# A change to a kernel

A Trainium2 kernel in raw Bass. Each change is traced through the code before it is run; then its result is given, and at the end why.

## The inputs

The reference program's inputs, by name, type and shape:

~~~text
x: float32 [64, 64, 128]
ctx_1024: float32 [64, 64, 128]
mask_BxS2_fk1: float32 [64, 64]
mask_BxS2_ik0: int32 [64, 64]
L0_xattn_Wq: float32 [128, 1024]
L0_xattn_Wk: float32 [128, 1024]
L0_xattn_Wv: float32 [128, 1024]
L0_xattn_Wo: float32 [1024, 128]
L0_ffn_rW1: float32 [128, 512]
L0_ffn_rb1: float32 [512]
L0_ffn_rW2: float32 [512, 512]
L0_ffn_rb2: float32 [512]
L0_ffn_rW3: float32 [512, 8]
L0_ffn_rb3: float32 [8]
L0_ffn_eW1: float32 [8, 128, 512]
L0_ffn_eb1: float32 [8, 512]
L0_ffn_eW2: float32 [8, 512, 128]
L0_ffn_eb2: float32 [8, 128]
L1_xattn_q_w: float32 [128, 128]
L1_xattn_q_b: float32 [128]
L1_xattn_k_w: float32 [128, 128]
L1_xattn_k_b: float32 [128]
L1_xattn_v_w: float32 [128, 128]
L1_xattn_v_b: float32 [128]
L1_ffn_kernel: bfloat16 [128, 128]
L1_ffn_input_scale: float32 [1]
L1_ffn_kernel_scale: float32 [1]
L1_ffn_bias: bfloat16 [128]
L2_xattn_Wq: float32 [128, 128]
L2_xattn_bq: float32 [128]
L2_xattn_Wk: float32 [128, 128]
L2_xattn_bk: float32 [128]
L2_xattn_Wv: float32 [128, 128]
L2_xattn_bv: float32 [128]
L2_xattn_Wo: float32 [128, 128]
L2_xattn_bo: float32 [128]
L2_ffn_router_w: float32 [8, 128]
L2_ffn_w1: float32 [8, 512, 128]
L2_ffn_b1: float32 [8, 512]
L2_ffn_w2: float32 [8, 128, 512]
L2_ffn_b2: float32 [8, 128]
L3_xattn_q_w: float32 [128, 128]
L3_xattn_q_b: float32 [128]
L3_xattn_k_w: float32 [128, 128]
L3_xattn_k_b: float32 [128]
L3_xattn_v_w: float32 [128, 128]
L3_xattn_v_b: float32 [128]
L3_xattn_o_w: float32 [128, 128]
L3_xattn_o_b: float32 [128]
L3_ffn_router_w: float32 [8, 128]
L3_ffn_experts_bias: float32 [8]
L3_ffn_w1: float32 [8, 128, 256]
L3_ffn_w3: float32 [8, 128, 256]
L3_ffn_w2: float32 [8, 256, 128]
L3_ffn_sw1: float32 [1, 128, 256]
L3_ffn_sw3: float32 [1, 128, 256]
L3_ffn_sw2: float32 [1, 256, 128]
~~~

## The kernel

This version passes the check below. Parts that the changes do not touch are left out, as marked.

~~~python
import itertools
from contextlib import ExitStack
import numpy as np
import concourse.bass as bass
from concourse import mybir
F32 = mybir.dt.float32
F32R = mybir.dt.float32r
BF16 = mybir.dt.bfloat16
U32 = mybir.dt.uint32
I32 = mybir.dt.int32
ALU = mybir.AluOpType
ACT = mybir.ActivationFunctionType
AX = mybir.AxisListType.X
P = 128
# ... lines 15 to 23 left out
UTOK = UNIT * P
EXPERTS = 8
# ... lines 26 to 73 left out
    def inside(self, n):
        return self.i is not None or 0 <= self.off < n
# ... lines 76 to 86 left out
    at = u.at(k, c)
# ... lines 88 to 94 left out
        self.bank = [self.banks[:, 512 * n:512 * n + 512] for n in range(8)]
# ... lines 96 to 128 left out
NEWTON_STEPS = 3
# ... lines 130 to 157 left out
    for _ in range(NEWTON_STEPS):
# ... lines 159 to 170 left out
def some_links(links, count):
    for _ in itertools.islice(links, count):
        pass
def norm_scale(core, dve, tiles):
    some_links(norm_links(core, dve, tiles), NORM_LINKS)
def normalize(core, u, out, rstd, sem, k=1, c=0):
    at = u.at(k, c)
    one = slice(at, at + 1) if isinstance(at, int) else bass.ds(at, 1)
    ins = core.nc.vector.tensor_scalar(out, tile_of(core.x, u, k, c), core.mean[:, one], rstd[:, one],
                                       ALU.subtract, ALU.mult)
    if sem is not None:
        ins.then_inc(sem, 1)
def allocate(core, names, stack=None):
    for group in names:
        core.groups[group] = GROUPS[group]
        core.loaded[group] = core.sem("loaded_" + group)
        core.loads[group] = DMA_INC * len(GROUPS[group])
# ... lines 188 to 191 left out
        for name, _, _ in GROUPS[group]:
# ... lines 193 to 195 left out
        for name, shape, _ in GROUPS[group]:
# ... lines 197 to 208 left out
    part = X_PIECES[n]
# ... lines 210 to 216 left out
        ins = core.nc.vector.bn_stats(core.stats[:, t], core.x[:, t])
# ... lines 218 to 220 left out
def wide_attention(core, later):
# ... lines 222 to 224 left out
    GROUP, SLOTS, MASKS, KEPT, LAG = 4, 2, 3, 3, 6
    TOK = GROUP * P
    N_GROUPS = TILES // GROUP
    with ExitStack() as stack:
# ... lines 229 to 257 left out
        normed, pt_made, pt_taken, headed = sem("normed"), sem("pt_made"), sem("pt_taken"), sem("headed")
        ht_taken, made_y, added = sem("ht_taken"), sem("made_y"), sem("added")
# ... lines 260 to 270 left out
        inside = lambda j: 0 <= j < TILES
# ... lines 272 to 274 left out
        with nc.Block() as block:
            @block.sync
            def _(sp):
# ... lines 278 to 289 left out
                for s in range(TILES + LAG):
                    if starts_group(s):
                        g = s // GROUP
                        slot, tiles = g % SLOTS, slice(s, s + GROUP)
# ... lines 294 to 654 left out
    for _ in range(n):
        core.nc.tensor.matmul(bank[:], core.w["route_lower"][:], moving, start=True, stop=True)
DUOS = TILES // 2
def duo_of(buffer, u):
    at = u.at(2, 0)
    span = slice(at, at + 2) if isinstance(at, int) else bass.ds(at, 2)
    return buffer[:, span, :]
def narrow_attention(core, name, over_keys, masked_keys, later=(), early=True):
# ... lines 663 to 670 left out
    with ExitStack() as stack:
# ... lines 672 to 676 left out
        x_t = sb("x_t", [P, 2 * P])
# ... lines 678 to 713 left out
        pt_made, pt_taken, headed = sem("pt_made"), sem("pt_taken"), sem("headed")
        halved, summed, inverted, scaled, normed = sem("halved"), sem("summed"), sem("inverted"), sem("scaled"), sem("normed")
        ht_made, ht_taken, made_y = sem("ht_made"), sem("ht_taken"), sem("made_y")
        based_ready, added, duo_stats_made = sem("based_ready"), sem("added"), sem("duo_stats_made")
        s_bank = core.bank[0:4]
        pt_bank = core.bank[4:6]
        p_bank = core.bank[6]
        h_bank = core.bank[7] if over_keys else core.bank[4]
# ... lines 722 to 726 left out
        with nc.Block() as block:
# ... lines 728 to 818 left out
            def _(dve):
# ... lines 820 to 865 left out
                def take_outputs(f):
                    dve.wait_ge(made_y, f.at(1, 1))
                    dve.wait_ge(based_ready, f.at(1, 1))
                    nc.vector.tensor_tensor(duo_of(core.x, f).rearrange(flat), y_bank[:, 256:512],
                                            based[f.parity][:].rearrange(flat), ALU.add).then_inc(added, 1)
# ... lines 871 to 897 left out
                def body(s):
# ... lines 899 to 911 left out
                    if f.inside(DUOS):
                        pv = h_bank[:, 0:2 * HEADS * (hd + 1)].rearrange("p (n d) -> p n d", d=hd + 1)
                        dve.wait_ge(headed, f.at(2, 2))
# ... lines 915 to 919 left out
                        if not projects:
                            dve.wait_ge(normed, f.at(1, 1))
                            dve.wait_ge(based_ready, f.at(1, 1))
                            nc.vector.tensor_tensor(duo_of(core.x, f), heads[:], based[f.parity][:], ALU.add).then_inc(added, 1)
# ... lines 924 to 931 left out
                def duo_stats(f):
                    dve.wait_ge(added, f.at(1, 1))
# ... lines 934 to 941 left out
            def _(act):
# ... lines 943 to 953 left out
                def take_top(b, n):
                    rows = slice(64 * n, 64 * n + 64)
                    act.wait_ge(top_turned, b.at(2, 1 + n))
                    nc.scalar.copy(top_t[rows], top_bank[n][rows, 0:P]).then_inc(top_taken, 1)
                def body(s):
# ... lines 959 to 961 left out
                    if f.inside(DUOS) and projects and over_keys:
                        act.wait_ge(ht_made, f.at(1, 1))
                        nc.scalar.copy(heads_t[:].rearrange(flat), h_bank[:, 0:256]).then_inc(ht_taken, 1)
                    if p.inside(DUOS):
                        act.wait_ge(xt_made, p.at(1, 1))
                        nc.scalar.copy(x_t[:], p_bank[:, 0:256]).then_inc(xt_taken, 1)
                    if s.inside(DUOS) and not over_keys:
                        normalise(s)
                    def take_probs(t):
                        for n in range(2):
                            act.wait_ge(pt_made, c.at(4, 2 * t + n + 1))
                            if n == 0 and c.past(1):
                                act.wait_ge(headed, c.at(2, -1 + t))
# ... lines 975 to 989 left out
                    if a.inside(DUOS) and not over_keys:
                        act.wait_ge(headed, a.at(1, 1))
                        if a.past(1):
                            act.wait_ge(made_y, a.at(1, 0))
                        nc.scalar.copy(heads_t[:].rearrange("p t g q -> p (t g q)"), h_bank[:, 0:4 * SEQ]).then_inc(ht_taken, 1)
                    if b.inside(DUOS) and not over_keys:
                        take_top(b, 1)
                        if b.past(2):
                            act.wait_ge(headed, b.at(1, -1))
# ... lines 999 to 1008 left out
                    if b.inside(DUOS):
                        if over_keys:
                            act.wait_ge(v_made, b.at(1, 1))
                            if b.past(2):
                                act.wait_ge(headed, b.at(2, -2))
# ... lines 1014 to 1027 left out
            def _(pe):
# ... lines 1029 to 1099 left out
                def outputs(u):
# ... lines 1101 to 1104 left out
                    else:
                        if u.past(1):
                            pe.wait_ge(added, u.at(1, 0))
# ... lines 1108 to 1138 left out
                def attend(u, t):
                    if t == 0:
                        pe.wait_ge(v_taken, u.at(1, 1))
                        if u.past(1):
                            if projects:
                                pe.wait_ge(added, u.at(1, 0))
# ... lines 1145 to 1155 left out
                    ins.then_inc(headed, 1)
                def attend_over_queries(u):
# ... lines 1158 to 1169 left out
                    ins.then_inc(headed, 1)
# ... lines 1171 to 1210 left out
    at = u.at(UNIT, 0)
# ... lines 1212 to 1257 left out
def fp8_product(core):
    nc, w = core.nc, core.w
    with ExitStack() as stack:
# ... lines 1261 to 1273 left out
        y_summed, added, stats_made = sem("y_summed"), sem("added"), sem("stats_made")
# ... lines 1275 to 1278 left out
        with nc.Block() as block:
            @block.vector
            def _(dve):
# ... lines 1282 to 1315 left out
                def stats(u):
                    dve.wait_ge(added, u + 1)
# ... lines 1318 to 1337 left out
            def _(pool):
                arrived(core, pool, "fp8")
                for u in range(UNITS):
                    pool.wait_ge(y_cast, u + 1)
                    if u >= 2:
                        pool.wait_ge(added, u - 1)
# ... lines 1344 to 1347 left out
                    nc.gpsimd.tensor_tensor(x_of(u), x_of(u), y_biased[u % 2][:], ALU.add).then_inc(added, 1)
            @block.scalar
            def _(act):
# ... lines 1351 to 1372 left out
                def take_turned(u):
# ... lines 1374 to 1376 left out
                    nc.scalar.copy(x_qt[u % 2][:], t_bf[u % 2]).then_inc(xt_taken, 1)
# ... lines 1378 to 1411 left out
def unit_stats(core, dve, added, u):
    dve.wait_ge(added, u.at(1, 1))
    dve.wait_ge(added, 1)
# ... lines 1415 to 1426 left out
def sparse_experts(core, name, out=None):
# ... lines 1428 to 1438 left out
    with ExitStack() as stack:
# ... lines 1440 to 1444 left out
        x_t = sb("x_t", [P, UNITS if gated else 2, UTOK])
        logits = sb("logits", [P, TILES, EXPERTS])
        match = sb("match", [P, TILES, EXPERTS])
        best = sb("best", [P, 2, TILES])
        first = sb("first", [P, TILES])
# ... lines 1450 to 1452 left out
        before = sb("before", [P, 2, (TILES + 1) * EXPERTS], BF16)
# ... lines 1454 to 1487 left out
        lt_made, lt_taken, logits_made = sem("lt_made"), sem("lt_taken"), sem("logits_made")
        route, counted, ranked = sem("route"), sem("counted"), sem("ranked")
# ... lines 1490 to 1506 left out
        place = {b: n for n, (routed, b) in enumerate(order) if routed}
        items = lambda n: order[n] if 0 <= n < len(order) else None
        with nc.Block() as block:
            @block.sync
            def _(sp):
# ... lines 1512 to 1514 left out
                for b in range(FILLED):
                    sp.wait_ge(y_taken, place[b] + 1)
# ... lines 1517 to 1532 left out
            def _(dve):
# ... lines 1534 to 1556 left out
                for n2 in range(2):
                    dve.wait_ge(logits_made, UNITS // 2 * (n2 + 1))
# ... lines 1559 to 1581 left out
                dve.wait_ge(ranked, 1)
# ... lines 1583 to 1626 left out
                def stage(b):
                    e = dve.value_load(expert_of[0:1, b:b + 1], min_val=first_e, max_val=first_e + EXPERTS - 1)
                    if b >= STAGED:
                        dve.wait_ge(y_taken, place[b - STAGED] + 1)
# ... lines 1631 to 1654 left out
            def _(act):
                arrived(core, act, name, "route")
                def take_logits(u):
                    act.wait_ge(lt_made, u + 1)
                    if u >= 2:
                        act.wait_ge(logits_made, u - 1)
                    nc.scalar.copy(logits_t[u % 2][:], lt_bank[u % 2][:, 0:P]).then_inc(lt_taken, 1)
                for u in range(UNITS):
# ... lines 1663 to 1665 left out
                    nc.scalar.copy(x_t[:, u if gated else u % 2], core.bank[u % 2][:]).then_inc(xt_taken, 1)
# ... lines 1667 to 1678 left out
                def stage(b):
                    e = act.value_load(expert_of[0:1, b:b + 1], min_val=first_e, max_val=first_e + EXPERTS - 1)
                    if b >= STAGED:
                        act.wait_ge(y_taken, place[b - STAGED] + 1)
# ... lines 1683 to 1688 left out
                for n in range(len(order) + TO_HIDDEN):
                    if items(n):
# ... lines 1691 to 1694 left out
                        nc.scalar.copy(xb_t[b % DEEP][:], turn_bank[b % 2][:, 0:P]).then_inc(turn_taken, 1)
# ... lines 1696 to 1705 left out
            def _(pe):
                arrived(core, pe, "ident", name, "route")
                def make_logits(u):
                    pe.wait_ge(xt_taken, u + 1)
                    if u >= 2:
                        pe.wait_ge(lt_taken, u - 1)
                    for t in range(UNIT):
                        ins = nc.tensor.matmul(lt_bank[u % 2][32 * t:32 * t + 32, 0:P], w[name + "_rw"][:],
                                               x_t[:, u if gated else u % 2, t * P:(t + 1) * P], start=True, stop=True)
                    ins.then_inc(lt_made, 1)
                def turn_logits(u):
                    pe.wait_ge(lt_taken, u + 1)
                    at = u % (UNITS // 2) * P
                    nc.tensor.transpose(logits_bank[2 * u // UNITS][:, at:at + P], logits_t[u % 2][:], w["ident"][:]).then_inc(logits_made, 1)
# ... lines 1720 to 1745 left out
                ins.then_inc(ranked, 1)
# ... lines 1747 to 1785 left out
QUAD = 4
# ... lines 1787 to 1789 left out
class Dispatch:
    def __init__(self, core, stack):
        sb = lambda n, shape, dt=F32: core.sb("moe3_" + n, shape, dt, stack)
        self.xhat = sb("xhat", [P, TILES, ROW])
        self.x_t = sb("x_t", [P, UNITS, UTOK])
        self.logits = [sb(f"logits{n}", [P, QUAD, EXPERTS]) for n in range(2)]
        self.match = sb("match", [P, QUAD, EXPERTS])
        self.best = sb("best", [P, 2, QUAD])
        self.first = sb("first", [P, QUAD])
        self.one_hot = [sb(f"one_hot{n}", [P, 2, QUAD, EXPERTS]) for n in range(2)]
        self.chosen = [sb(f"chosen{n}", [P, QUAD, EXPERTS], BF16) for n in range(2)]
        self.tally = sb("tally", [P, EXPERTS])
        self.seen = [sb(f"seen{n}", [P, EXPERTS], BF16) for n in range(2)]
        self.ranks = sb("ranks", [P, QUAD, EXPERTS])
        self.placed = sb("placed", [P, 2, QUAD, EXPERTS])
        self.pos = sb("pos", [P, 2, QUAD])
# ... lines 1806 to 1809 left out
        self.sent = [core.sem(f"moe3_sent{n}") for n in range(QUAD)]
        self.bumped = core.sem("moe3_bumped")
    def send(self, core, pool, g, k, after):
        nc = core.nc
        tiles = slice(QUAD * g, QUAD * g + QUAD)
        pool.wait_ge(self.slotted, g + 1)
        if k == 1:
            for t in range(QUAD):
                pool.wait_ge(self.sent[t], after * DMA_INC)
            nc.gpsimd.tensor_copy(self.xhat[:, tiles, P].bitcast(U32), core.w["route_dest"][:, 1, tiles]).then_inc(self.bumped, 1)
            pool.wait_ge(self.bumped, g + 2)
        for t in range(QUAD):
            at = QUAD * g + t
            nc.gpsimd.indirect_dma_start(
                core.rows, bass.IndirectOffsetOnAxis(ap=self.slot[:, k, at:at + 1], axis=0), self.xhat[:, at], None
            ).then_inc(self.sent[t], DMA_INC)
# ... lines 1826 to 1831 stand in the diff
BACK_AT = {2: [3, 4], 3: [5], 4: [6, 7], 5: [8], 6: [9, 10], 7: [11], 8: [12], 9: [13], 10: [14], 11: [15]}
BACK_LINKS = {3: 2, 4: 3, 7: 4, 11: 5}
def attention_into_experts(core, d, out):
# ... lines 1835 to 1839 left out
    STEPS_ALL = DUOS + 4
# ... lines 1841 to 1848 left out
    with ExitStack() as stack:
# ... lines 1850 to 1858 left out
        x_t = sb("x_t", [P, 2 * P])
# ... lines 1860 to 1877 left out
        pt_made, pt_taken, headed = sem("pt_made"), sem("pt_taken"), sem("headed")
        inverted, normed = sem("inverted"), sem("normed")
        ht_made, ht_taken, made_y = sem("ht_made"), sem("ht_taken"), sem("made_y")
        based_ready, added, duo_stats_made = sem("based_ready"), sem("added"), sem("duo_stats_made")
# ... lines 1882 to 1884 left out
        quad_normed, row_ready, rt_made, rt_taken = sem("quad_normed"), sem("row_ready"), sem("rt_made"), sem("rt_taken")
        logits_made, logits_taken = sem("logits_made"), sem("logits_taken")
        chosen_made, ranked, rank_taken, seen_made = sem("chosen_made"), sem("ranked"), sem("rank_taken"), sem("seen_made")
        s_bank, pt_bank, p_bank, h_bank = core.bank[0:4], core.bank[4:6], core.bank[6], core.bank[7]
        y_of = lambda t: h_bank[:, 256 + t * P:256 + (t + 1) * P]
        row_of = lambda v: v.rearrange("p (t e) -> p t e", e=EXPERTS)
        LOGITS_AT, RANKS_AT = 288, 320
        small_bank = lambda late: pt_bank[0] if late else h_bank
        rank_of = lambda late: row_of(small_bank(late)[:, RANKS_AT:RANKS_AT + QUAD * EXPERTS])
        inside = lambda u: 0 <= u < DUOS
# ... lines 1895 to 1926 left out
        with nc.Block() as block:
# ... lines 1928 to 1955 left out
            def _(pool):
# ... lines 1957 to 1968 left out
                def add_back(duo):
                    tiles = slice(2 * duo, 2 * duo + 2)
# ... lines 1971 to 1976 left out
                    nc.gpsimd.tensor_tensor(core.x[:, tiles], core.x[:, tiles], y_back[:, 0, tiles], ALU.add).then_inc(back_first, 1)
                    pool.wait_ge(back_first, duo + 1)
                    nc.gpsimd.tensor_tensor(core.x[:, tiles], core.x[:, tiles], y_back[:, 1, tiles], ALU.add).then_inc(back_both, 1)
# ... lines 1980 to 1983 left out
                def add_backs(s):
                    duos = [duo for duo in BACK_AT.get(s, []) if duo >= BACK_BY_POOL]
# ... lines 1986 to 1989 left out
                for s in range(STEPS_ALL):
# ... lines 1991 to 1993 left out
                    if inside(c):
                        if c >= 2:
                            pool.wait_ge(added, c - 1)
# ... lines 1997 to 1999 left out
                        if BACK_AHEAD + c < DUOS:
                            bring_back(BACK_AHEAD + c)
# ... lines 2002 to 2011 stand in the diff
                d.send(core, pool, 6, 1, 14)
                d.send(core, pool, 7, 1, 14)
# ... lines 2014 to 2020 left out
            def _(dve):
# ... lines 2022 to 2030 left out
                def norm_part(g, part):
                    tiles = slice(QUAD * g, QUAD * g + QUAD)
                    even, odd = core.stats[:, tiles, 1], core.stats[:, tiles, 4]
# ... lines 2034 to 2059 left out
                    else:
                        nc.vector.scalar_tensor_tensor(d.shift[:, tiles], mean, -1.0, rstd, ALU.mult, ALU.mult).then_inc(quad_normed, 1)
                NORM_PARTS = 6 + 3 * NEWTON_STEPS
                def norm_of(g):
                    for part in range(NORM_PARTS):
                        norm_part(g, part)
                        yield
                def choose_part(g, part):
                    logits, one_hot = d.logits[g % 2], d.one_hot[g % 2]
                    shape = [P, QUAD, EXPERTS]
                    k = part // 6
# ... lines 2071 to 2077 stand in the diff
                    elif part in (1, 7):
                        mark(nc.vector.tensor_tensor(d.match[:], logits[:], d.best[:, k].unsqueeze(2).to_broadcast(shape), ALU.is_equal))
                    elif part in (2, 8):
                        mark(nc.vector.tensor_tensor(d.match[:], d.match[:], w["route_reverse"][:].unsqueeze(1).to_broadcast(shape), ALU.mult))
                    elif part in (3, 9):
                        mark(nc.vector.tensor_reduce(d.first[:], d.match[:], AX, ALU.max))
                    elif part in (4, 10):
                        mark(nc.vector.tensor_tensor(one_hot[:, k], d.match[:], d.first[:].unsqueeze(2).to_broadcast(shape), ALU.is_equal))
                    elif part == 5:
                        mark(nc.vector.scalar_tensor_tensor(logits[:], one_hot[:, 0], MASKED, logits[:], ALU.mult, ALU.add))
                    else:
                        nc.vector.tensor_tensor(d.apart[:, QUAD * g:QUAD * g + QUAD], d.best[:, 1], d.best[:, 0], ALU.subtract)
                        if g >= 2:
# ... lines 2091 to 2099 stand in the diff
                        yield
                    tally_first(g)
# ... lines 2102 to 2115 stand in the diff
                    mark(nc.vector.tensor_reduce(d.tally[:], d.chosen[g % 2][:].rearrange("p t e -> p e t"), AX, ALU.add))
                def tally_second(g):
                    settled()
                    dve.wait_ge(seen_made, g + 1)
# ... lines 2120 to 2128 stand in the diff
                def take_ranks(g, late):
                    dve.wait_ge(ranked, g + 1)
                    dve.wait_ge(slot_link, slottings[0])
                    nc.vector.tensor_tensor(d.ranks[:], rank_of(late), w["route_region"][:].unsqueeze(1).to_broadcast([P, QUAD, EXPERTS]),
                                            ALU.add).then_inc(rank_taken, 1)
                PLACE_PARTS = 3
                def places_of(g):
                    one_hot = d.one_hot[g % 2]
                    dve.wait_ge(rank_taken, g + 1)
                    slotting(nc.vector.tensor_tensor(d.placed[:], one_hot[:], d.ranks[:].unsqueeze(1).to_broadcast([P, 2, QUAD, EXPERTS]),
                                                     ALU.mult))
                    yield
                    dve.wait_ge(slot_link, slottings[0])
                    slotting(nc.vector.tensor_reduce(d.pos[:].rearrange("p k t -> p (k t)"), d.placed[:].rearrange("p k t e -> p (k t) e"),
                                                     AX, ALU.add))
                    yield
                    dve.wait_ge(slot_link, slottings[0])
                    nc.vector.tensor_copy(d.slot[:, :, QUAD * g:QUAD * g + QUAD], d.pos[:]).then_inc(d.slotted, 1)
                    yield
                def place(g):
                    some_links(places_of(g), PLACE_PARTS)
                def shifts(tiles):
# ... lines 2151 to 2231 left out
                choosing, norming, placing, to_back = (iter(()) for _ in range(4))
                LAST_LINKS = 6
                for s in range(STEPS_ALL):
# ... lines 2235 to 2237 left out
                    def one_of_each():
                        some_links(placing, 1)
                        some_links(choosing, 1)
                        some_links(norming, 1)
                        some_links(to_back, 1)
# ... lines 2243 to 2251 left out
                    if inside(f):
                        dve.wait_ge(made_y, f + 1)
                        dve.wait_ge(based_ready, f + 1)
                        nc.vector.tensor_tensor(pair(core.x, f).rearrange(flat), h_bank[:, 256:512], based[f % 2][:].rearrange(flat),
                                                ALU.add).then_inc(added, 1)
                    one_of_each()
                    if inside(b):
                        shift_down(b, 0)
                        one_of_each()
                        shift_down(b, 1)
                    one_of_each()
                    if inside(f):
                        dve.wait_ge(added, f + 1)
                        nc.vector.bn_stats(core.stats[:, 2 * f], core.x[:, 2 * f])
                        one_of_each()
# ... lines 2267 to 2272 left out
                    if s % 2 == 1 and (s - 5) // 2 in range(QUADS):
                        norming = norm_of((s - 5) // 2)
                    if s in BACK_LINKS:
                        some_links(to_back, NORM_LINKS)
                        to_back = scale_back(BACK_LINKS[s])
                        if s == 3:
# ... lines 2279 to 2296 stand in the diff
                        nc.vector.tensor_tensor(
                            heads[:].rearrange("p t (h d) -> p (t h) d", d=hd), pv[:, :, 0:hd],
                            inverse[:].unsqueeze(2).to_broadcast([P, 2 * HEADS, hd]), ALU.mult).then_inc(normed, 1)
                    one_of_each()
# ... lines 2301 to 2333 stand in the diff
                place(7)
                finish(6)
                finish(7)
# ... lines 2337 to 2381 left out
            def _(act):
                arrived(core, act, name)
                def row(u):
                    act.wait_ge(quad_normed, u // 2 + 1)
                    for t in range(2 * u, 2 * u + 2):
# ... lines 2387 to 2396 stand in the diff
                        act.wait_ge(y_taken, place_at[b - STAGED] + 1)
                    nc.scalar.copy(staged[b % STAGED][:], w["moe3_pack"][:, bass.ds(e, 1), :].rearrange("p a c -> p (a c)")
# ... lines 2399 to 2405 left out
                for s in range(STEPS_ALL):
                    f, c, b, p = s - 4, s - 3, s - 2, s - 1
                    if inside(f):
                        act.wait_ge(ht_made, f + 1)
                        nc.scalar.copy(heads_t[:].rearrange(flat), h_bank[:, 0:256]).then_inc(ht_taken, 1)
                    if inside(p):
                        act.wait_ge(xt_made, p + 1)
                        nc.scalar.copy(x_t[:], p_bank[:, 0:256]).then_inc(xt_taken, 1)
                    def take_probs(t):
                        for n in range(2):
                            act.wait_ge(pt_made, 4 * c + 2 * t + n + 1)
                            if n == 0 and c >= 1:
                                act.wait_ge(headed, 2 * c - 1 + t)
# ... lines 2419 to 2435 left out
                    if inside(s):
# ... lines 2437 to 2439 left out
                        for t in range(2):
                            at = 2 * s + t
# ... lines 2442 to 2452 stand in the diff
                            act.wait_ge(headed, 2 * b - 2)
                        else:
                            act.wait_ge(zeroed, 6)
                        for h2 in range(2):
                            rows = slice(SEQ * h2, SEQ * h2 + SEQ)
# ... lines 2458 to 2467 stand in the diff
                open_gate(4)
# ... lines 2469 to 2475 stand in the diff
                for n in range(TAKEN_EARLY, len(order) + TO_HIDDEN):
                    if item(n) and item(n)[0]:
# ... lines 2478 to 2481 left out
                        nc.scalar.copy(xb_t[b % DEEP][:], turn_bank[b % 2][:, 0:P]).then_inc(turn_taken, 1)
# ... lines 2483 to 2499 left out
            def _(pe):
# ... lines 2501 to 2516 left out
                def heads_back(u):
                    pe.wait_ge(normed, u + 1)
                    for t in range(2):
                        ins = nc.tensor.transpose(h_bank[:, t * P:(t + 1) * P], heads[:, t], w["ident"][:])
# ... lines 2521 to 2530 left out
                def probs_back(u, t):
                    pe.wait_ge(shifted, 2 * u + 1 + t)
                    for n in range(2):
                        if t == 1:
                            pe.wait_ge(pt_taken, 4 * u + 1 + n)
# ... lines 2536 to 2542 stand in the diff
                                                      probs[u % 2][:, t, 2 * f:2 * f + 2].rearrange("p h k -> p (h k)"), w["ident"][:])
                        ins.then_inc(pt_made, 1)
# ... lines 2545 to 2549 left out
                def project(u):
# ... lines 2551 to 2553 left out
                    nc.tensor.matmul(p_bank[:, 0:256], w["attn3_wq"][:], x_t[:], start=True, stop=True).then_inc(projected, 1)
# ... lines 2555 to 2565 left out
                def attend(u, t):
                    if t == 0:
                        pe.wait_ge(v_taken, u + 1)
                        if u >= 1:
                            pe.wait_ge(added, u)
                    for n in range(2):
                        pe.wait_ge(pt_taken, 4 * u + 2 * t + n + 1)
                        for g in range(4):
                            f = 4 * n + g
                            for b in range(2):
                                at = (t * PAIRS + f) * 2 * (hd + 1)
                                ins = nc.tensor.matmul(h_bank[half(b), at:at + 2 * (hd + 1)], probs_t[t][:, f, half(b)],
                                                       v_bd[u % 2][:, t, b, f].rearrange("p h d -> p (h d)"), start=True, stop=True)
                    ins.then_inc(headed, 1)
                def rows_back(u, at):
                    pe.wait_ge(row_ready, u + 1)
# ... lines 2582 to 2592 stand in the diff
                    pe.wait_ge(chosen_made, g + 1)
                    pe.wait_ge(seen_made, g + 1)
                    chosen, seen, out = d.chosen[g % 2], d.seen[g % 2], rank_of(late)
                    nc.tensor.matmul(out, w["route_lower"][:], chosen[:], start=True, stop=False)
                    for t in range(1, QUAD):
                        nc.tensor.matmul(out[:, t:QUAD], w["route_ones"][:], chosen[:, 0:QUAD - t], start=False, stop=False)
                    nc.tensor.matmul(out, w["route_ones"][:], seen[:].unsqueeze(1).to_broadcast([P, QUAD, EXPERTS]),
                                     start=False, stop=True).then_inc(ranked, 1)
                def to_hidden(m):
                    routed, b = item(m)
                    if routed:
                        pe.wait_ge(turn_taken, b + 1)
                        pe.wait_ge(staged_w, b + 1)
                        weights, rhs = staged[b % STAGED][:], xb_t[b % DEEP][:]
                    else:
                        weights, rhs = w["moe3_pack"][:, 0], d.x_t[:, b // UNIT, b % UNIT * P:(b % UNIT + 1) * P]
                    if m >= DEEP:
                        pe.wait_ge(hid_ready, m - DEEP + 1)
                    for k in range(2 * nf):
                        ins = nc.tensor.matmul(hid_bank[m % DEEP][:, k * P:(k + 1) * P], weights[:, k * P:(k + 1) * P], rhs,
                                               start=True, stop=True)
                    ins.then_inc(hid_made, 1)
                def to_output(m):
                    routed, b = item(m)
                    weights = staged[b % STAGED][:] if routed else w["moe3_pack"][:, 0]
                    pe.wait_ge(hid_ready, m + 1)
                    if m >= 2:
                        pe.wait_ge(y_taken, m - 1)
                    for f in range(nf):
                        at = w2_at + f * P
                        ins = nc.tensor.matmul(y_bank[m % 2][:, 0:P], hidden[m % DEEP][:, f], weights[:, at:at + P],
                                               start=(f == 0), stop=(f == nf - 1))
                    ins.then_inc(y_made, 1)
# ... lines 2626 to 2630 left out
                for s in range(STEPS_ALL):
# ... lines 2632 to 2643 left out
                        project(p)
                    if s == 1:
                        keep_warm(core, s_bank[3], 4)
# ... lines 2647 to 2697 stand in the diff
                pe.wait_ge(rank_taken, QUADS)
                pe.wait_ge(seen_made, QUADS + 1)
                nc.tensor.matmul(count_bank[:, 0:EXPERTS], w["route_ones"][:], d.seen[QUADS % 2][:], start=True, stop=True).then_inc(counted, 1)
                for n in range(TAKEN_EARLY, len(order) + TO_OUTPUT):
# ... lines 2702 to 2709 left out
                    if item(n - TO_HIDDEN):
                        to_hidden(n - TO_HIDDEN)
                    if n == TAKEN_EARLY + 1:
                        spell()
                    if item(n - TO_OUTPUT):
                        to_output(n - TO_OUTPUT)
class RingUses:
    def __init__(self, ring):
        self.ring, self.at = ring, {}
# ... lines 2719 to 2741 left out
    def add(self, name, key, count, first=0):
# ... lines 2743 to 2750 left out
SLOTS = 2 * CAPACITY
GROUP = 2
# ... lines 2753 to 2759 left out
def capacity_experts(core):
# ... lines 2761 to 2765 left out
    with ExitStack() as stack:
# ... lines 2767 to 2781 left out
        row, row_inv = sb("row", [P, UNIT]), sb("row_inv", [P, UNIT])
# ... lines 2783 to 2795 left out
        lt_made, lt_taken, logits_made = sem("lt_made"), sem("lt_taken"), sem("logits_made")
# ... lines 2797 to 2802 left out
        with nc.Block() as block:
# ... lines 2804 to 2820 left out
            def _(dve):
# ... lines 2822 to 2840 left out
                def outputs(pair):
                    g, e = 2 * pair // EXPERTS, 2 * pair % EXPERTS
                    dve.wait_ge(outs_made, pair + 1)
                    if g >= 2 and e == 0:
                        last = GROUP * (g - 1) - 1
                        dve.wait_ge(made[uses.bank("output", last, 1)], uses.past("output", last, 1))
# ... lines 2847 to 2859 left out
                def choose(u):
                    logits = small[:, 0:UNIT * EXPERTS].rearrange("p (t e) -> p t e", t=UNIT)
                    dve.wait_ge(logits_made, u + 1)
# ... lines 2863 to 2942 left out
            def _(act):
# ... lines 2944 to 2958 left out
                def rows(name, u, out):
                    for g in range(2):
                        bank = bank_of(name, u, g)
                        nc.scalar.copy(out[g][0:half, :], bank[0:half, :]).then_inc(taken[uses.bank(name, u, g)], 1)
# ... lines 2963 to 2971 left out
                for s in range(STEPS):
# ... lines 2973 to 2978 left out
                    if s + 1 < UNITS:
                        act.wait_ge(transposed, s + 1)
                        nc.scalar.copy(x_high[:], t_bank[:]).then_inc(high_taken, 1)
# ... lines 2982 to 3012 left out
            def _(pe):
# ... lines 3014 to 3090 left out
                for s in range(STEPS):
# ... lines 3092 to 3098 left out
                    if s - 1 in range(UNITS):
# ... lines 3100 to 3106 left out
                        ins.then_inc(logits_made, 1)
# ... lines 3108 to 3164 left out
        core = Core(nc, stack, args)
        small = ["const", "attn1", "moe_const", "route", "dispatch", "fp8", "attn2", "attn3"]
        allocate(core, ["ident"] + small)
        core.rows, core.cleared = nc.dram_tensor("moe3_rows", (SLOT_SPACE, ROW), F32).ap(), core.sem("moe3_cleared")
# ... lines 3169 to 3183 left out
        core.results2 = nc.dram_tensor("moe2_results", (FILLED * P, D), F32).ap()
        core.slot2, core.weight2 = core.sb("moe2_slot", [P, 2, TILES], U32), core.sb("moe2_weight", [P, 2, TILES])
# ... lines 3186 to 3198 left out
def kernel(**inputs):
# ... lines 3200 to 3231 left out
    row = lambda v: np.broadcast_to(v[None, :], (P, v.shape[0]))
# ... lines 3233 to 3298 left out
~~~

## The check

Each version is built for the chip and then run in the instruction-level simulator with its race detector on. The run must end, and the outputs must be finite and agree with the reference within bounds. A version can fail by a data race, a semaphore race, a deadlock, NaN or inf, wrong values, a read of memory that it has not written, or a refusal by the build. The simulator fills memory that was never written with NaN and refuses most reads of bytes that still belong to an earlier tile.

## Change 1, to the kernel above

~~~diff
--- before.py
+++ after.py
@@ -1826,6 +1826,7 @@
 SHARED_FIRST = 26
 TAKEN_EARLY = 15
 LOADS = 16
+SENDS_AT = {11: [(0, 0)], 12: [(0, 1), (1, 0)], 13: [(1, 1), (2, 0)]}
 BACK_AHEAD = 8
 BACK_BY_POOL = 6
 BACK_PARTS = [range(0, 1), range(1, 3), range(3, 6), range(6, 8), range(8, 12), range(12, 16)]
@@ -2002,10 +2003,8 @@
                     if s != 4:
                         add_backs(s)
                     if s >= 11:
-                        g, k = (s - 11) // 2, (s - 11) % 2
-                        d.send(core, pool, g, k, 2 * g + 1)
-                d.send(core, pool, 4, 1, 9)
-                d.send(core, pool, 5, 0, None)
+                        for g, k in SENDS_AT.get(s, [((s - 9) // 2, (s - 9) % 2)]):
+                            d.send(core, pool, g, k, 2 * g + 1)
                 d.send(core, pool, 5, 1, 11)
                 d.send(core, pool, 6, 0, None)
                 d.send(core, pool, 7, 0, None)
@@ -2071,7 +2070,7 @@
                     settled()
                     if part == 0 or part == 6:
                         if part == 0:
-                            dve.wait_ge(logits_taken, 2 * g + 2)
+                            dve.wait_ge(logits_taken, g + 1)
                             if g >= 1:
                                 dve.wait_ge(chosen_made, g)
                         mark(nc.vector.tensor_reduce(d.best[:, k], logits[:], AX, ALU.max))
@@ -2091,9 +2090,6 @@
                             dve.wait_ge(ranked, g - 1)
                         nc.vector.tensor_tensor(d.chosen[g % 2][:], one_hot[:, 0], one_hot[:, 1], ALU.add).then_inc(chosen_made, 1)
                 CHOOSE_PARTS = 12
-                def choose_parts(g, first, last):
-                    for part in range(first, last):
-                        choose_part(g, part)
                 def choice_of(g):
                     for part in range(CHOOSE_PARTS):
                         choose_part(g, part)
@@ -2102,14 +2098,13 @@
                     yield
                     tally_second(g)
                     yield
-                def take_logits(n, tiles, at, bank):
-                    dve.wait_ge(logits_made, n + 1)
-                    g, t = at // QUAD, at % QUAD
+                def take_logits(g, bank):
+                    dve.wait_ge(logits_made, g + 1)
                     if g >= 2:
                         dve.wait_ge(chosen_made, g - 1)
-                    nc.vector.tensor_tensor(d.logits[g % 2][:, t:t + tiles], row_of(bank[:, LOGITS_AT:LOGITS_AT + tiles * EXPERTS]),
-                                            w["moe3_rb"][:].unsqueeze(1).to_broadcast([P, tiles, EXPERTS]), ALU.add
-                                            ).then_inc(logits_taken, tiles // 2)
+                    nc.vector.tensor_tensor(d.logits[g % 2][:], row_of(bank[:, LOGITS_AT:LOGITS_AT + QUAD * EXPERTS]),
+                                            w["moe3_rb"][:].unsqueeze(1).to_broadcast([P, QUAD, EXPERTS]), ALU.add
+                                            ).then_inc(logits_taken, 1)
                 def tally_first(g):
                     dve.wait_ge(chosen_made, g + 1)
                     settled()
@@ -2120,9 +2115,6 @@
                     if g >= 1:
                         dve.wait_ge(ranked, g)
                     nc.vector.tensor_tensor(d.seen[(g + 1) % 2][:], d.seen[g % 2][:], d.tally[:], ALU.add).then_inc(seen_made, 1)
-                def tally(g):
-                    tally_first(g)
-                    tally_second(g)
                 def slotting(ins):
                     slottings[0] += 1
                     ins.then_inc(slot_link, 1)
@@ -2279,18 +2271,15 @@
                             some_links(to_back, NORM_LINKS)
                     one_of_each()
                     if inside(c):
+                        dve.wait_ge(headed, 2 * c + 2)
+                    if s >= 7 and s % 2 == 1:
+                        take_logits((s - 7) // 2, h_bank)
+                        choosing = choice_of((s - 7) // 2)
+                    if s >= 8 and s % 2 == 0:
+                        take_ranks((s - 8) // 2, False)
+                        placing = places_of((s - 8) // 2)
+                    if inside(c):
                         pv = h_bank[:, 0:2 * HEADS * (hd + 1)].rearrange("p (n d) -> p n d", d=hd + 1)
-                        dve.wait_ge(headed, 2 * c + 2)
-                        if s >= 7:
-                            dve.wait_ge(logits_made, s - 6)
-                            if s >= 10 and s % 2 == 0:
-                                dve.wait_ge(ranked, (s - 8) // 2)
-                            take_logits(s - 7, 2, 2 * (s - 7), h_bank)
-                            if s >= 10 and s % 2 == 0:
-                                take_ranks((s - 10) // 2, False)
-                                placing = places_of((s - 10) // 2)
-                            if s % 2 == 0:
-                                choosing = choice_of((s - 8) // 2)
                         nc.vector.reciprocal(inverse[:], pv[:, :, hd]).then_inc(inverted, 1)
                         one_of_each()
                         dve.wait_ge(inverted, c + 1)
@@ -2301,33 +2290,29 @@
                     if s % 2 == 1 or s in BACK_LINKS:
                         for _ in range(LAST_LINKS):
                             one_of_each()
-                some_links(choosing, CHOOSE_PARTS + 2)
+                for _ in range(LAST_LINKS + 2):
+                    one_of_each()
                 multiply(2)
                 multiply(3)
-                some_links(norming, NORM_PARTS)
                 finish(0)
                 finish(1)
-                dve.wait_ge(ranked, 6)
-                take_logits(12, 4, 24, pt_bank[0])
-                take_ranks(5, True)
-                place(5)
+                take_ranks(6, True)
+                place(6)
                 multiply(4)
                 multiply(5)
-                choose_parts(6, 0, 6)
                 finish(2)
                 finish(3)
-                choose_parts(6, 6, CHOOSE_PARTS)
-                tally(6)
-                take_logits(13, 4, 28, pt_bank[1])
+                take_logits(7, pt_bank[1])
+                choosing = choice_of(7)
+                some_links(choosing, 1)
                 multiply(6)
+                some_links(choosing, 1)
                 multiply(7)
-                choose_parts(7, 0, 6)
+                some_links(choosing, 1)
                 finish(4)
+                some_links(choosing, 1)
                 finish(5)
-                take_ranks(6, True)
-                place(6)
-                choose_parts(7, 6, CHOOSE_PARTS)
-                tally(7)
+                some_links(choosing, CHOOSE_PARTS - 2)
                 multiply(8)
                 multiply(9)
                 take_ranks(7, True)
@@ -2387,10 +2372,9 @@
                         ins = nc.scalar.activation(d.xhat[:, t, 0:P], core.x[:, t], ACT.Identity, bias=d.shift[:, t:t + 1],
                                                    scale=core.rstd[:, t:t + 1])
                     ins.then_inc(row_ready, 1)
-                def take_rows(n, first, count):
-                    act.wait_ge(rt_made, n + 1)
-                    at = first % 2 * 2 * P
-                    nc.scalar.copy(d.x_t[:, first // 2, at:at + 2 * P * count], pt_bank[1][:, 0:2 * P * count]).then_inc(rt_taken, 1)
+                def take_rows(g):
+                    act.wait_ge(rt_made, g + 1)
+                    nc.scalar.copy(d.x_t[:, g], pt_bank[1][:]).then_inc(rt_taken, 1)
                 def stage(b):
                     e = act.value_load(known_at[0:1, 0, b:b + 1], min_val=first_e, max_val=first_e + EXPERTS - 1)
                     if b >= STAGED:
@@ -2442,11 +2426,9 @@
                             ins = nc.scalar.activation(xhat[s % 2][:, t], core.x[:, at], ACT.Identity, bias=shift[:, at:at + 1],
                                                        scale=core.rstd[:, at:at + 1])
                         ins.then_inc(xhat_ready, 1)
-                    if 0 <= s - 6 < 12:
+                    if s >= 6 and s % 2 == 0:
                         row(s - 6)
-                    if s == 18:
-                        row(12)
-                        row(13)
+                        row(s - 5)
                     if inside(b):
                         act.wait_ge(v_made, b + 1)
                         if b >= 2:
@@ -2458,10 +2440,8 @@
                             ins = nc.scalar.copy(v_bd[b % 2][rows, :, :, :, h2, 0:hd].rearrange("p t b f d -> p (t b f) d"),
                                                  p_bank[rows, 0:256].rearrange("p (n d) -> p n d", d=hd))
                         ins.then_inc(v_taken, 1)
-                    if 0 <= s - 6 < 12:
-                        take_rows(s - 6, s - 6, 1)
-                    if s == 18:
-                        take_rows(12, 12, 2)
+                    if s >= 6 and s % 2 == 0:
+                        take_rows((s - 6) // 2)
                     if s == STEPS_ALL - 2:
                         for m in range(4):
                             open_gate(m)
@@ -2469,7 +2449,7 @@
                 open_gate(5)
                 row(14)
                 row(15)
-                take_rows(13, 14, 2)
+                take_rows(7)
                 for m in range(6, 13):
                     open_gate(m)
                 act.wait_ge(chosen_made, QUADS)
@@ -2536,7 +2516,7 @@
                         elif u >= 1:
                             pe.wait_ge(pt_taken, 4 * u - 1 + n)
                         if t == 0 and n == 1 and u >= 4:
-                            pe.wait_ge(rt_taken, u - 3)
+                            pe.wait_ge(rt_taken, (u - 2) // 2)
                         for g in range(4):
                             f = 4 * n + g
                             ins = nc.tensor.transpose(pt_bank[n][:, g * P:g * P + P],
@@ -2582,11 +2562,11 @@
                     for t in range(2):
                         ins = nc.tensor.transpose(pt_bank[1][:, at + t * P:at + t * P + P], d.xhat[:, 2 * u + t, 0:P], w["ident"][:])
                     return ins
-                def make_logits(n, first, count, bank):
-                    pe.wait_ge(rt_taken, n + 1)
-                    for t in range(2 * count):
-                        at, to = first % 2 * 2 * P + t * P, LOGITS_AT + t * EXPERTS
-                        ins = nc.tensor.matmul(bank[:, to:to + EXPERTS], d.x_t[:, first // 2, at:at + P],
+                def make_logits(g, bank):
+                    pe.wait_ge(rt_taken, g + 1)
+                    for t in range(QUAD):
+                        to = LOGITS_AT + t * EXPERTS
+                        ins = nc.tensor.matmul(bank[:, to:to + EXPERTS], d.x_t[:, g, t * P:t * P + P],
                                                w["moe3_rw"][:, 0:EXPERTS], start=True, stop=True)
                     ins.then_inc(logits_made, 1)
                 def rank(g, late):
@@ -2647,51 +2627,47 @@
                     if inside(c):
                         attend(c, 0)
                         attend(c, 1)
-                    if 0 <= s - 7 < 12:
-                        make_logits(s - 7, s - 7, 1, h_bank)
-                    if s >= 10 and s % 2 == 0:
-                        rank((s - 10) // 2, False)
+                    if s >= 7 and s % 2 == 1:
+                        if s == STEPS_ALL - 1:
+                            pe.wait_ge(added, DUOS)
+                        make_logits((s - 7) // 2, h_bank)
                     if inside(b):
                         values(b)
+                    if s >= 8 and s % 2 == 0:
+                        rank((s - 8) // 2, False)
                     if inside(p):
                         scores(p)
                     if s == 2:
                         keep_warm(core, core.bank[5], 4)
-                    if 0 <= s - 6 < 12:
-                        rows_back(s - 6, 0).then_inc(rt_made, 1)
-                    if s == 18:
-                        rows_back(12, 0)
-                        rows_back(13, 256).then_inc(rt_made, 1)
+                    if s >= 6 and s % 2 == 0:
+                        rows_back(s - 6, 0)
+                        rows_back(s - 5, 256).then_inc(rt_made, 1)
                     if s == STEPS_ALL - 2:
                         pe.wait_ge(shifted, 2 * DUOS)
                         for m in range(4):
                             to_hidden(m)
-                make_logits(12, 12, 2, pt_bank[0])
                 pe.wait_ge(v_taken, DUOS)
                 pe.wait_ge(added, DUOS)
-                pe.wait_ge(logits_taken, 12)
-                pe.wait_ge(rank_taken, 5)
+                pe.wait_ge(logits_taken, 7)
+                pe.wait_ge(rank_taken, 6)
                 for m in range(2):
                     to_output(m)
                     to_hidden(m + 4)
-                rank(5, True)
+                rank(6, True)
                 rows_back(14, 0)
                 rows_back(15, 256).then_inc(rt_made, 1)
                 for m in range(2, 4):
                     to_output(m)
                     to_hidden(m + 4)
-                make_logits(13, 14, 2, pt_bank[1])
+                make_logits(7, pt_bank[1])
                 for m in range(4, 6):
-                    to_output(m)
-                    to_hidden(m + 4)
-                pe.wait_ge(logits_taken, 14)
-                pe.wait_ge(rank_taken, 6)
-                rank(6, True)
-                for m in range(6, 8):
                     to_output(m)
                     to_hidden(m + 4)
                 pe.wait_ge(rank_taken, 7)
                 rank(7, True)
+                for m in range(6, 8):
+                    to_output(m)
+                    to_hidden(m + 4)
                 to_output(8)
                 to_hidden(12)
                 to_output(9)
~~~

### Trace

1. Hunks in order.
- `SENDS_AT`: new table of Pool sends by step.
- Pool loop: sends follow the table, then `(s - 9) // 2, (s - 9) % 2`; the tail sends of (4,1) and (5,0) go. Touches `slotted`, `sent[t]`, `bumped`.
- `choose_part`: `logits_taken` target becomes `g + 1`.
- `choose_parts` and `tally` removed.
- `take_logits(g, bank)`: a whole quad, one increment.
- DVE loop: logits at odd s >= 7, ranks at even s >= 8, both on `h_bank`.
- DVE tail: eight `one_of_each`; quad 6 ranks moved.
- ACT: `row` twice and `take_rows(g)` on even s >= 6; `pt_bank[1]`, `d.x_t`.
- PE: `rt_taken` target in `probs_back`, `make_logits(g, bank)`, `rank`, `rows_back`, tail order.

2. Sizes. `take_ranks` and `QUADS` loops imply 8 quads, so DUOS is 16 and `STEPS_ALL = DUOS + 4` is 20. With c = s-3, f = s-4: rows of quad g at s = 2g+6 (g 0..6, s 6..18); logits at s = 2g+7 (7..19); ranks at s = 2g+8 (g 0..5, 8..18). Quad 7 rows and logits, and ranks 6 and 7, are in the tail. `rt_made`, `rt_taken`, `logits_made` and `logits_taken` each reach 7 in the loop and 8 in the tail. PE, ACT and DVE use the same targets `g + 1`.

3. Shapes. `d.x_t[:, g]` is `UTOK` wide; the old code packed two halves of 2*P at `first % 2 * 2 * P`, so that is 512, equal to `pt_bank[1]`. The two `rows_back` fill columns 0:256 and 256:512. Logits fill 288:320, ranks 320:352, clear of each other.

4. Is `pt_bank[1]` overwritten before ACT reads it? `probs_back(u, 0)` is at s = u+3. u=4 (s=7) waits `rt_taken` 1, rows of s=6. u=5 waits 1. u=6 (s=9) waits 2, rows of s=8. u=15 (s=18) waits 6, rows of s=16. Conversely `rows_back` follows `attend(c, 1)`, which waited `pt_taken` for the whole duo. In the tail, `rows_back(14, 0)` follows `make_logits(6)`, which waited `rt_taken` 7. Each overwrite is held.

5. `h_bank`. Odd s: attend, then logits; DVE waits `headed` 2c+2 and `logits_made` before it reads the logits or the heads. Even s: DVE waits `headed`, then `ranked`, before `reciprocal`, so no DVE read meets the rank matmuls. The next PE write is `heads_back`, behind `pe.wait_ge(normed, u + 1)`; `normed` is issued after `take_logits` and `take_ranks` on the strict FIFO of VectorE (the Trainium skill's PSUM page). Logits at 288 lie in y's 256:512, but attend waits `added, u`, so y has been read. At s=19 there is no attend; the new `pe.wait_ge(added, DUOS)` supplies that order, and DVE issues its 16th `added` before `take_logits(6)`. After the loop PE waits `logits_taken` 7 and `rank_taken` 6, exactly the quads left in `h_bank`.

6. Accumulation: `rank` starts with start=True on the full output and no other start falls in that bank until its last matmul. Per the skill's PSUM page start clears bits, not data, so finished heads in 0:288 survive.

7. Can DVE block in `take_ranks(g)` before it has issued quad g's `chosen_made`? That needs 12 links. Quad 0, set at s=7: one after `reciprocal`, one after heads, six at the end, 8. At s=8 before `take_ranks`: after `added`, inside b, after b, inside f, before c, 5 more, 13. Quad 5 is tightest: s=17 gives 8; at s=18 b=16 is outside, leaving 4, so 12. Unprinted lines can only add. `chosen_made` is part 11, the twelfth link: just enough.

8. Other waits of `rank(g)`: `seen_made` g+1 needs tally g-1, done a quad earlier. Part 11 waits `ranked` g-1 and `tally_second(g)` waits `ranked` g, both from earlier PE steps. `values(b)` now precedes `rank`; could it wait on DVE work after `take_ranks`? The printed DVE work after it is reciprocal, heads and links; none frees `p_bank`. ACT's only work after `row` is the v copy, which follows `values`.

9. `quad_normed`: ACT's `row(s - 6)` and `row(s - 5)` both wait for quad (s-6)/2. Norm has 6+9 = 15 links. Quad 6, set at s=17: 1+1+1+6 = 9; s=18: 4 printed before ranks, 2 after, 15. So `quad_normed` 7 is issued inside step 18, before DVE waits `made_y` 16 at s=19. Quad 7: 8 links at s=19 and 8 in the tail, 16, covering the removed `some_links(norming, NORM_PARTS)`. Quad 6's choice: 7 at s=19 plus 8 is 15, against 14 needed. Ample.

10. Tail, PE against DVE. PE: outputs 0,1 and hidden 4,5; rank 6; rows 14,15; outputs 2,3; logits 7; outputs 4,5; rank 7; outputs 6,7. DVE: choice 6 complete, multiply 2,3, finish 0,1, ranks 6, multiply 4,5, finish 2,3, logits 7, choice links between multiply 6,7 and finish 4,5, then ranks 7. `rank(6)` finds `chosen_made` 7 and `seen_made` 7. `finish(2)` needs rows 14,15, whose `quad_normed` 8 came early. `finish(4)` and `finish(5)` need outputs 4,5, which PE issues before waiting in `rank(7)`. Choice 7 gets 1+1+1+1+10 = 14 links. `multiply(8)`, `multiply(9)` need hidden 8,9, issued before `rank(7)`. No cycle.

11. Removed `pe.wait_ge(logits_taken, 14)`: is a later PE write to `pt_bank[1]` still behind the DVE read? `rank(7)` waits `chosen_made` 8, issued after `take_logits(7)`. Rank 7 over rank 6 in `pt_bank[0]` waits `rank_taken` 7.

12. DVE buffers. `d.logits[g % 2]` is rewritten behind `chosen_made` g-1. `d.one_hot[g % 2]` is read by placing(g), set at 2g+8 with three links, before choosing(g+2) at 2g+11. `d.ranks` waits `slot_link`.

13. Pool order: (0,0), (0,1), (1,0), (1,1), (2,0), (2,1), ... (5,0) at s=19, then (5,1). Before each (g,1) up to (5,1) exactly 2g+1 sends have been issued, matching the wait, so all counted DMAs are complete. The SENDS_AT burst at 12 and 13 keeps this: (1,1) finds 3, and (2,1) finds 5. (6,1) finds 14 as before.

14. Can Pool stall DVE? (2,0) at s=13 needs `slotted` 3: ranks at s=12, two links there, the third in s=13. DVE's `added` in s=13 needs `based_ready` 10, which Pool's duo loop at step 12 (c=9, if c = s-3 as elsewhere; the definition is left out) supplies before the step-13 send. (5,0) at s=19 needs the third link at s=19; DVE's `added` there needs `based_ready` 16 from Pool step 18. `add_backs` ends at s=11, before the first send of that step, so it is not delayed.

15. Early reads of route weights: PE already uses `route_lower` in `keep_warm`. DVE's arrival lines are left out; no printed line ties them to a step.

16. Every suspicion closed. The riskiest access is the `h_bank` logits write at s=19, closed by `pe.wait_ge(added, DUOS)`; next is the exact 12-link count at s=18. What remains rests on left-out lines, and the forecast is a pass.

Verdict before the run: it passes the check (chance of passing: 86 in 100).

### Result

The version passed the check. It also gave the right result on a Trainium2 chip.

## Why change 1 passed

A near version deadlocked:

~~~text
DeadlockException: Deadlock detected!
simulate(): machine quiescent with 20 timeline(s) still parked — deadlock:
  core 0 I-19110: parked on SemWait { wait: SyncWait { sync_type: semaphore, id: 126, ant_name: Some("moe3_sent0"), wait_mode: sem_ge_imm, wait_value: Some(256), wait_reg: None }, receive_overhead_ns: 0 }
  core 0 I-20779: parked on SemWait { wait: SyncWait { sync_type: semaphore, id: 125, ant_name: Some("moe3_slotted"), wait_mode: sem_ge_imm, wait_value: Some(8), wait_reg: None }, receive_overhead_ns: 8 }
[cut]
~~~

From that version to this one:

~~~diff
--- before.py
+++ after.py
@@ -2291,5 +2291,5 @@
                         for _ in range(LAST_LINKS):
                             one_of_each()
-                for _ in range(LAST_LINKS):
+                for _ in range(LAST_LINKS + 2):
                     one_of_each()
                 multiply(2)
~~~

The place that could most easily break is the tail loop that finishes generators still open after the last step. Each link runs one part.

At s = 19 `norming = norm_of(7)` gets 8 links in the printed lines (one, one, then `LAST_LINKS` = 6) of the `NORM_PARTS` = 6 + 3·3 = 15 it needs. `choosing = choice_of(6)`, set one link later, gets 7 of `CHOOSE_PARTS` + 2 = 14. `for _ in range(LAST_LINKS + 2)` adds 8, giving 16 and 15: one spare each.

The near version's 6 give 14 and 13. The missing norm link is likely the part that increments `quad_normed`, so ACT's `row(14)`, waiting for 8, would stop, then PE's `rows_back(14, 0)`, then DVE. Independently, `tally_second(6)` is dropped, so `seen_made` never reaches the 8 that `rank(7, True)` and `tally_second(7)` wait for. Either way `place(7)` is never reached.

The message agrees: one wait is `moe3_slotted` at 8, which `d.send` for quad 7 needs; the other is `moe3_sent0` at 256, sixteen sends of 16. The printed part, two of 20 parked timelines, does not name the first stalled wait, so that order is likely only.

The deciding rule comes from the code: a generator left partly consumed never emits its remaining increments.

The trace in hindsight. The forecast was right. Step 9 decided it: 16 links against 15 for quad 7's norm and 15 against 14 for quad 6's choice, both correct on recount. One clause of step 8 is false: ACT's work after `row` is not only the v copy, since `take_rows` follows in the same step, and at s = 18 the `open_gate` calls do too. It does no harm, because that work stands after the v copy, which already waits for `values`, and `take_rows` reads `pt_bank[1]`, not `p_bank`. Step 9's "Ample" overstates its own count. The margin is one link in each, and the near version, two links shorter, shows this was the fragile place; step 16 ranked the s = 19 `h_bank` write and the 12-link count at s = 18 above it. Steps 7, 9 and 14 count links in partly printed loops, step 8 relies on unprinted `p_bank` users, step 14 on c = s-3 in Pool, and step 15 on unprinted arrival lines and on which function holds `route_lower`. The pass settles these doubts for this version in the simulator; the chip run shows a right result.

To carry over. When explicit full drains of part-by-part generators are replaced by a fixed number of shared links, count for every open generator the links it gets from its creation to the drain's end against its number of parts, and name the wait its last part feeds.
